# A change to a kernel

A Trainium2 kernel in raw Bass. Each change is traced through the code before it is run; then its result is given, and at the end why.

## The inputs

From the reference program:

~~~python
kernel_name = 'mk_decoder_preln_d4_seqx_r8_54ed21'
~~~

The reference program's inputs, by name, type and shape:

~~~text
x: float32 [4, 256, 256]
ctx_2048: float32 [4, 256, 256]
L0_attn_Wq: float32 [256, 512]
L0_attn_Wk: float32 [256, 256]
L0_attn_Wv: float32 [256, 256]
L0_attn_Wo: float32 [512, 256]
L0_ffn_up_kernel: float32 [256, 1024]
L0_ffn_up_bias: float32 [1024]
L0_ffn_down_kernel: float32 [1024, 256]
L0_ffn_down_bias: float32 [256]
L1_attn_ln1_g: float32 [256]
L1_attn_ln1_b: float32 [256]
L1_attn_ln2_g: float32 [256]
L1_attn_ln2_b: float32 [256]
L1_attn_tm_w: float32 [256]
L1_attn_tm_u: float32 [256]
L1_attn_tm_mu_r: float32 [256]
L1_attn_tm_mu_k: float32 [256]
L1_attn_tm_mu_v: float32 [256]
L1_attn_tm_Wr: float32 [256, 256]
L1_attn_tm_Wk: float32 [256, 256]
L1_attn_tm_Wv: float32 [256, 256]
L1_attn_tm_Wout: float32 [256, 256]
L1_attn_cm_mu_r: float32 [256]
L1_attn_cm_mu_k: float32 [256]
L1_attn_cm_Wr: float32 [256, 256]
L1_attn_cm_Wk: float32 [256, 256]
L1_attn_cm_Wv: float32 [256, 256]
L1_xattn_gamma: float32 []
L1_ffn_down_w: float32 [256, 128]
L1_ffn_down_b: float32 [128]
L1_ffn_up_w: float32 [128, 256]
L1_ffn_up_b: float32 [256]
L1_ffn_router_w: float32 [256, 8]
L1_ffn_router_b: float32 [8]
L1_ffn_shared_w1: float32 [128, 128]
L1_ffn_shared_b1: float32 [128]
L1_ffn_shared_w2: float32 [128, 128]
L1_ffn_shared_b2: float32 [128]
L1_ffn_core_w: float32 [256, 256]
L1_ffn_core_b: float32 [256]
L1_ffn_e0_w1: float32 [128, 128]
L1_ffn_e0_b1: float32 [128]
L1_ffn_e0_w2: float32 [128, 128]
L1_ffn_e0_b2: float32 [128]
L1_ffn_e1_w1: float32 [128, 256]
L1_ffn_e1_b1: float32 [256]
L1_ffn_e1_w2: float32 [256, 128]
L1_ffn_e1_b2: float32 [128]
L1_ffn_e2_w1: float32 [128, 384]
L1_ffn_e2_b1: float32 [384]
L1_ffn_e2_w2: float32 [384, 128]
L1_ffn_e2_b2: float32 [128]
L1_ffn_e3_w1: float32 [128, 512]
L1_ffn_e3_b1: float32 [512]
L1_ffn_e3_w2: float32 [512, 128]
L1_ffn_e3_b2: float32 [128]
L1_ffn_e4_w1: float32 [128, 128]
L1_ffn_e4_b1: float32 [128]
L1_ffn_e4_w2: float32 [128, 128]
L1_ffn_e4_b2: float32 [128]
L1_ffn_e5_w1: float32 [128, 256]
L1_ffn_e5_b1: float32 [256]
L1_ffn_e5_w2: float32 [256, 128]
L1_ffn_e5_b2: float32 [128]
L1_ffn_e6_w1: float32 [128, 384]
L1_ffn_e6_b1: float32 [384]
L1_ffn_e6_w2: float32 [384, 128]
L1_ffn_e6_b2: float32 [128]
L1_ffn_e7_w1: float32 [128, 512]
L1_ffn_e7_b1: float32 [512]
L1_ffn_e7_w2: float32 [512, 128]
L1_ffn_e7_b2: float32 [128]
L2_attn_wq: float32 [256, 256]
L2_attn_wk: float32 [256, 64]
L2_attn_wv: float32 [256, 64]
L2_attn_wo: float32 [256, 256]
L2_ffn_router_w: float32 [16, 256]
L2_ffn_w_gate: float32 [16, 256, 176]
L2_ffn_w_up: float32 [16, 256, 176]
L2_ffn_w_down: float32 [16, 176, 256]
L2_ffn_sh_gate: float32 [256, 704]
L2_ffn_sh_up: float32 [256, 704]
L2_ffn_sh_down: float32 [704, 256]
L2_ffn_sh_gate_w: float32 [256, 1]
L3_attn_wq: float32 [256, 256]
L3_attn_wk: float32 [256, 64]
L3_attn_wv: float32 [256, 64]
L3_attn_wo: float32 [256, 256]
L3_xattn_w: float32 [256]
L3_xattn_u: float32 [256]
L3_ffn_W_up: float32 [1024, 256]
L3_ffn_W_gate: float32 [1024, 256]
L3_ffn_W_down: float32 [256, 1024]
~~~

## The kernel

This version passes the check below. Parts that the changes do not touch are left out, as marked.

~~~python
from contextlib import ExitStack
import numpy as np
import concourse.bass as bass
from concourse import mybir
F32 = mybir.dt.float32
BF16 = mybir.dt.bfloat16
U32 = mybir.dt.uint32
ALU = mybir.AluOpType
ACT = mybir.ActivationFunctionType
AX = mybir.AxisListType.X
P = 128
B, T, D = 4, 256, 256
TT = B * T // P
KD = D // P
CH = 512
NCH = B * T // CH
# ... lines 17 to 41 left out
PARTS_Q = (0, 0, 1, 0, 1, 2, 1, 2)
PARTS_K = (0, 1, 0, 2, 1, 0, 2, 1)
NSTACK = {8: 8, 16: 6}
def columns(sizes):
    at, n = {}, 0
    for name, size in sizes.items():
        at[name] = (n, size)
# ... lines 49 to 53 left out
V_AT, V_N = columns(V_SIZES)
R_AT, R_N = columns(R_SIZES)
RING2 = 4
RINGG = 2
# ... lines 58 to 61 left out
C_AT, C_N = columns(C_SIZES)
# ... lines 63 to 65 left out
        at, n = C_AT[name]
# ... lines 67 to 71 left out
    for hd, paired in ((32, False), (8, True), (16, False)):
# ... lines 73 to 80 left out
        rows = np.zeros((P, r, 4))
# ... lines 82 to 96 left out
def build_decoder(nc, x, ctx, wa, wb, wl, w2f, vec, rowv, const, out):
    es = ExitStack()
    def sb(name, shape, dt=F32):
        return es.enter_context(nc.sbuf_tensor(name, shape, dt))
    def sem(name):
        return es.enter_context(nc.semaphore(name))
    X = sb("X", [P, TT, D])
    H = sb("H", [P, TT, D])
    HT = sb("HT", [P, KD, B * T])
    CX = sb("CX", [P, TT, D])
    CXT = sb("CXT", [P, KD, B * T])
    WA = sb("WA", [P, A_N])
    VEC = sb("VEC", [P, V_N])
# ... lines 110 to 115 left out
    PS = es.enter_context(nc.psum_tensor("PS", [P, 8, 512], F32))
    gate_rows = nc.dram_tensor("gate_rows", [E2 + 1, B * T], F32, kind="Internal").ap()
    q_parts, k_parts = (nc.dram_tensor(x, [3, D, B * T], BF16, kind="Internal").ap() for x in ("q_parts", "k_parts"))
    xq_parts, xk_parts = (nc.dram_tensor(x, [3, TT * P, D], BF16, kind="Internal").ap() for x in ("xq_parts", "xk_parts"))
    def part(store, at, name, k=None):
# ... lines 121 to 126 left out
    vv = lambda name: part(VEC, V_AT, name)
# ... lines 128 to 141 left out
    S = {n: sem(n) for n in names}
    done = dict.fromkeys(names, 0)
    def link(eng, ins, name):
        done[name] += 1
        ins.then_inc(S[name], 1)
        eng.wait_ge(S[name], done[name])
# ... lines 148 to 166 left out
            def _(dve):
                dve.tensor_copy(identb[:], ident)
                dve.tensor_scalar(maskb[:], cst("tril"), -1.0, -NEG, ALU.add, ALU.mult)
            @block.tensor
            def _(pe):
                pe.wait_ge(S["ctx_in"], 16)
                for g in range(TT // 2):
                    for k in range(KD):
                        for j in range(2):
                            last = pe.transpose(PS[:, g, k * 256 + j * P:k * 256 + (j + 1) * P],
                                                CX[:, 2 * g + j, k * P:(k + 1) * P], ident)
                    last.then_inc(S["ctx_turned"], 1)
            @block.scalar
            def _(act):
                for g in range(TT // 2):
                    act.wait_ge(S["ctx_turned"], g + 1)
                    act.activation(CXT[:, :, g * 256:(g + 1) * 256],
                                   PS[:, g, :].rearrange("p (k n) -> p k n", k=KD), ACT.Copy)
    def layernorm(src, dst, dstT=None, gain=None, shift=None, first=False, rows=None, pre=None, split=None):
        with ExitStack() as st:
# ... lines 187 to 189 left out
            std = st.enter_context(nc.sbuf_tensor("std" + tag, [P, TT], F32))
# ... lines 191 to 194 left out
            with nc.Block() as block:
# ... lines 196 to 253 left out
                if split is not None:
                    @block.gpsimd
                    def _(pool):
# ... lines 257 to 260 left out
                        for g in range(NG + 1):
                            if g < NG:
                                pool.wait_ge(S["part_h"], d["part_h"] + g + 1)
                                pool.tensor_tensor(split[1][:, g], dst[:, 2 * g:2 * g + 2, :], split[0][:, g, 0], ALU.subtract
                                                   ).then_inc(S["rest"], 1)
# ... lines 266 to 268 left out
                    def _(sp):
                        for g in range(NG):
                            split[2](sp, g, d)
# ... lines 272 to 298 left out
    def add_product(dst):
        def pre(dve, g):
            v = dst[:, 2 * g:2 * g + 2, :]
            link(dve, dve.tensor_tensor(v, v, PS[:, 2 * g:2 * g + 2, 0:D], ALU.add), "dve_chain")
        return pre
# ... lines 304 to 307 left out
            link(dve, dve.tensor_tensor(v, ps, v, ALU.add), "dve_chain")
# ... lines 309 to 311 left out
    def attention(hd, units, causal, scale, q_of, k_of, v_of, out_of, softcap=None, gamma=None,
# ... lines 313 to 318 left out
        with ExitStack() as st:
# ... lines 320 to 325 left out
            PR = tmp("PR", [P, 2, 2, 512])
            PT = tmp("PT", [P, 2, 2, 512])
# ... lines 328 to 350 left out
            with nc.Block() as block:
                if stack is not None:
                    @block.sync
                    def _(sp):
                        stack[3](sp)
                @block.gpsimd
                def _(pool):
# ... lines 358 to 365 left out
                    def batch(bb, last):
                        for u in range(units):
# ... lines 368 to 372 left out
                            pool.tensor_copy(QS[:, u % 2, :], q_of(bb, u)).then_inc(S["q_staged"], 1)
# ... lines 374 to 466 left out
                def _(dve):
                    dve.nop().then_inc(S["copied_a"], 1)
                    dve.nop().then_inc(S["heads_out"], 2)
                    def maxima(bb, i):
                        G = bb * NU + i
                        pr = i % 2
                        if softcap is not None:
                            dve.wait_ge(S["bias"], G + (1 + d["bias"]))
# ... lines 475 to 488 left out
                        dve.tensor_scalar(NB[:, pr], MX[:, pr], -scale, None, ALU.mult).then_inc(S["bias"], 1)
# ... lines 490 to 494 left out
                    def normalise(bb, u):
# ... lines 496 to 506 left out
                        ins.then_inc(S["heads_out"], 1)
# ... lines 508 to 527 left out
                def _(act):
                    act.nop().then_inc(S["copied_b"], 1)
                    act.nop().then_inc(S["exps"], 2)
                    def exps(bb, i):
# ... lines 532 to 534 left out
                        if softcap is not None:
                            act.wait_ge(S["scores"], G + (1 + 2 * npair + d["scores"]))
                            for m in range(2):
                                n = P * (m + 1) if causal else T
                                v = PR[:, pr, :, m * T:m * T + n]
                                ins = act.activation(v, PS[:, 2 * pr:2 * pr + 2, m * T:m * T + n], ACT.Tanh, scale=scale / softcap)
                                if m == 1:
                                    ins.then_inc(S["exps"], 1)
                            act.wait_ge(S["exps"], G + (3 + d["exps"]))
                            for m in range(2):
                                n = P * (m + 1) if causal else T
                                v = PR[:, pr, :, m * T:m * T + n]
                                ins = act.activation(v, v, ACT.Exp, scale=softcap)
                            ins.then_inc(S["bias"], 1)
                            return
                        act.wait_ge(S["bias"], G + (1 + d["bias"]))
                        for h in range(2):
                            for m in range(2):
                                n = P * (m + 1) if causal else T
                                ins = act.activation(PR[:, pr, h, m * T:m * T + n], PS[:, 2 * pr + h, m * T:m * T + n],
                                                     ACT.Exp, bias=NB[:, pr, 2 * h + m:2 * h + m + 1], scale=scale)
                        ins.then_inc(S["exps"], 1)
# ... lines 557 to 578 left out
    def project(w, nq, hd, QT, KT, V, arrived=None, split=None, first=None):
# ... lines 580 to 583 left out
        work = [(w["q"], w["qp"], QT, j, c) for j in range(nq) for c in range(NCH)]
        work += [(w["k"], w["kp"], KT, j, c) for j in range(2) for c in range(NCH)]
        if split is not None:
            work = [(a, ap, to, j, c) for c in range(NCH) for (a, ap, to, j, c2) in work if c2 == c]
        NW = len(work) // NCH
        with ExitStack() as st:
            tag = str(nc.next_id())
            if split is not None:
                SPL = st.enter_context(nc.sbuf_tensor("SPL" + tag, [P, NW, 3, CH], BF16))
            RC = st.enter_context(nc.sbuf_tensor("RC" + tag, [P, 2, CH], F32))
            RS = st.enter_context(nc.sbuf_tensor("RS" + tag, [P, 2, CH], F32))
            ROT, REST = RC, RS
            with nc.Block() as block:
                @block.tensor
                def _(pe):
                    if arrived is not None:
                        pe.wait_ge(*arrived)
# ... lines 601 to 616 left out
                def _(dve):
                    if first is not None:
                        first(dve)
                    for n, (_, _, dst, j, c) in enumerate(work):
                        dve.wait_ge(S["proj"], d["proj"] + n + 1)
                        if split is not None and n >= 2:
                            dve.wait_ge(S["part_l"], d["part_l"] + n - 1)
# ... lines 624 to 629 left out
                        if split is None:
                            dve.tensor_tensor(dst[:, j, c * CH:(c + 1) * CH], RC[:, n % 2], RS[:, n % 2], ALU.add)
                        else:
                            dve.tensor_tensor(ROT[:, n % 2], RC[:, n % 2], RS[:, n % 2], ALU.add).then_inc(S["rope_sum"], 1)
                if split is not None:
                    @block.gpsimd
                    def _(pool):
                        for n in range(len(work)):
                            spl = SPL[:, n % NW]
                            pool.wait_ge(S["rope_sum"], d["rope_sum"] + n + 1)
                            pool.wait_ge(S["part_h"], d["part_h"] + n + 1)
                            pool.tensor_tensor(REST[:, n % 2], ROT[:, n % 2], spl[:, 0], ALU.subtract).then_inc(S["rest"], 1)
                            pool.wait_ge(S["part_m"], d["part_m"] + n + 1)
# ... lines 643 to 649 stand in the diff
                        spl = SPL[:, n % NW]
                        if n >= NW:
                            act.wait_ge(S["parts_out"], d["parts_out"] + 16 * NW)
                        act.wait_ge(S["rope_sum"], d["rope_sum"] + n + 1)
# ... lines 654 to 659 stand in the diff
        done["proj"] += len(work)
        done["rope_cos"] += len(work)
        done["rope_sin"] += len(work)
        done["v_proj"] += TT
        done["v_out"] += TT
        if split is not None:
            for name in ("rope_sum", "part_h", "rest", "part_m", "part_l"):
                done[name] += len(work)
    def fetch_parts(sp, hd, dst, src, order, name):
        for base in range(2 if hd == 8 else 1):
            for j in range(NSTACK[hd]):
# ... lines 671 to 680 stand in the diff
            SK = s2.enter_context(nc.sbuf_tensor(f"SK{layer}", [P, nbase, 4, B * T], BF16))
            rows = nbase * NSTACK[hd] * hd
            at0 = dict(done)
            NR = nbase * NSTACK[hd] * 2 * 16
            def fetch(sp, c):
                cs = slice(c * CH, (c + 1) * CH)
                if hd == 8:
                    half = lambda a, which, u: a[which, u * P:(u + 1) * P, cs]
                    q_src = lambda which, u: half(q_parts, which, u).rearrange("(a d) t -> d a t", d=hd)
                    k_src = lambda which, u: half(k_parts, which, u).rearrange("(s r d) t -> d s r t", r=r, d=hd)[:, :, 0]
                else:
                    q_src = lambda which, base: q_parts[which, :, cs].rearrange("(a d) t -> d a t", d=hd)
# ... lines 693 to 713 stand in the diff
            def arrivals(bb):
                c = bb * T // CH if isinstance(bb, int) else 1
                return [(f"stacked{c}", at0[f"stacked{c}"] + NR)]
            per = nq // 2
            def queries(b, u, s, quad, lo, n):
                blk = s * r + quad if hd == 8 else (4 * u + s) * r + quad
                return SQ[0:rows, blk, bass.ds(b * T + lo, n)]
            def keys(b, u, s, quad, lo, n):
                a = SK[0:rows, u, s] if hd == 8 else SK[0:rows, 0, 2 * u + s // 2]
                return a[:, bass.ds(b * T + lo, n)]
            attention(hd, nq, True, scale, q_of=None, k_of=None,
                      v_of=lambda b, u, n: V[:, 2 * b + n, (u // per) * P:(u // per + 1) * P],
                      out_of=lambda b, u: (QT[:, u, bass.ds(b * T, T)], None),
# ... lines 727 to 733 stand in the diff
            QT = st.enter_context(nc.sbuf_tensor(f"QT{layer}", [P, nq, B * T], F32))
            KT = st.enter_context(nc.sbuf_tensor(f"KT{layer}", [P, 2, B * T], F32))
            V = st.enter_context(nc.sbuf_tensor(f"V{layer}", [P, TT, D], F32))
            project(w, nq, hd, QT, KT, V, arrived)
            per = nq // 2
            attention(hd, nq, True, scale,
                      q_of=lambda b, u: QT[:, u, bass.ds(b * T, T)],
                      k_of=lambda b, u: KT[:, u // per, bass.ds(b * T, T)],
# ... lines 742 to 747 stand in the diff
                  k_of=lambda b, u: CX[:, 2 * b + u, :],
                  v_of=lambda b, u, n: CXT[:, n, bass.ds((2 * b + u) * P, P)],
                  out_of=lambda b, u: (X[:, 2 * b + u, :], True), gamma=gamma)
    def quantise_fp4():
        raw = WA[:, A_AT["upT0"][0]:A_AT["upT0"][0] + 4096]
        n = 2048
        tag = str(nc.next_id())
        with ExitStack() as st:
            def tmp(name, shape, dt=F32):
                return st.enter_context(nc.sbuf_tensor(name + tag, shape, dt))
            AB, SG, LO, HI = (tmp(x, [P, n]) for x in ("AB", "SG", "LO", "HI"))
            am, pw, iv = (tmp(x, [P, n // 32]) for x in ("am", "pw", "iv"))
            grp = lambda a: a[:].rearrange("p (g w) -> p g w", w=32)
            wide = lambda a: a[:].rearrange("p (g w) -> p g w", w=1).to_broadcast([P, n // 32, 32])
            d = dict(done)
            with nc.Block() as block:
                @block.scalar
                def _(act):
# ... lines 766 to 770 left out
                    for g in range(8):
                        act.wait_ge(S["turned"], d["turned"] + g + 1)
                        if g < 4:
                            k, f = g // 2, 4 * (g % 2)
                            dst = wA("up0", KD)[:, k, f * P:(f + 4) * P]
# ... lines 776 to 801 left out
                @block.tensor
                def _(pe):
                    upT, dnT = wA("upT0", 8), wA("dnT0", KD)
                    for g in range(8):
                        pe.wait_ge(S["dve_mark"], d["dve_mark"] + 1 + g // 4)
                        for j in range(4):
                            if g < 4:
                                src = upT[:, 4 * (g % 2) + j, (g // 2) * P:(g // 2 + 1) * P]
                            else:
                                f = 2 * (g - 4) + j // 2
                                src = dnT[:, j % 2, f * P:(f + 1) * P]
                            last = pe.transpose(PS[:, g, j * P:(j + 1) * P], src, ident)
                        last.then_inc(S["turned"], 1)
# ... lines 815 to 821 stand in the diff
        with ExitStack() as st:
            def tmp(name, shape, dt=F32):
                return st.enter_context(nc.sbuf_tensor(name + tag, shape, dt))
            AO = tmp("AO", [P, NCH, CH])
            MO = tmp("MO", [P, NCH, CH])
            HO = tmp("HO", [P, NCH, CH])
            with nc.Block() as block:
                if load is not None:
                    @block.sync
                    def _(sp):
                        load(sp, d)
# ... lines 833 to 839 stand in the diff
                            pe.wait_ge(S[name], d[name] + NCH * (i - 1) + c + 1)
                        for half, w in enumerate((up, gate) if two else (up,)):
                            for k in range(KD):
                                last = pe.matmul(PS[:, 2 * c + half, :], w(i, k), HT[:, k, c * CH:(c + 1) * CH],
                                                 start=k == 0, stop=k == KD - 1)
                        last.then_inc(S["up_ps"], 1)
                    def go_down(i, c):
                        src, name = (HO, "pool_mark") if gates is not None else (MO, "mult_out") if two else (AO, "act_out")
                        pe.wait_ge(S[name], d[name] + NCH * i + c + 1)
                        for j in range(TPC):
                            t = c * TPC + j
                            last = pe.matmul(PS[:, 4 + t // 2, (t % 2) * D:(t % 2 + 1) * D], src[:, c, j * P:(j + 1) * P],
                                             down(i), start=i == 0 and t % 2 == 0, stop=i == n - 1,
                                             skip_group_check=True)
                        last.then_inc(S["down_ps"], 1)
                    for c in range(NCH):
                        go_up(0, c)
                    for i in range(n):
                        for c in range(NCH):
# ... lines 859 to 862 left out
                def _(act):
                    for i in range(n):
                        for c in range(NCH):
                            act.wait_ge(S["up_ps"], d["up_ps"] + NCH * i + c + 1)
                            if i >= 1:
                                name = "mult_out" if two else "down_ps"
                                act.wait_ge(S[name], d[name] + NCH * (i - 1) + c + 1)
                            if two:
                                ins = act.activation(AO[:, c], PS[:, 2 * c, :], ACT.Silu,
                                                     scale=1.0 if scales is None else scales[:, 0:1])
                            else:
                                ins = act.activation(AO[:, c], PS[:, 2 * c, :], ACT.Gelu_apprx_tanh, bias=bias[:, i:i + 1])
                            ins.then_inc(S["act_out"], 1)
                if two:
                    @block.vector
                    def _(dve):
                        for i in range(n):
                            for c in range(NCH):
                                dve.wait_ge(S["act_out"], d["act_out"] + NCH * i + c + 1)
                                if i >= 1:
                                    name = "pool_mark" if gates is not None else "down_ps"
                                    dve.wait_ge(S[name], d[name] + NCH * (i - 1) + c + 1)
                                if scales is None:
                                    ins = dve.tensor_tensor(MO[:, c], PS[:, 2 * c + 1, :], AO[:, c], ALU.mult)
                                else:
# ... lines 888 to 893 stand in the diff
                        row = rv("b_dn0").rearrange("p (a n) -> p a n", a=1).to_broadcast([P, TT, D])
                        pool.tensor_tensor(X[:], X[:], row, ALU.add).then_inc(S["pool_mark"], 1)
                if gates is not None:
                    @block.gpsimd
                    def _(pool):
                        for i in range(n):
                            for c in range(NCH):
                                pool.wait_ge(S["mult_out"], d["mult_out"] + NCH * i + c + 1)
                                if c == 0:
                                    pool.wait_ge(S[f"g_slot{i % RINGG}"], 32 * (i // RINGG + 1))
                                if i >= 1:
                                    pool.wait_ge(S["down_ps"], d["down_ps"] + NCH * (i - 1) + c + 1)
                                pool.tensor_tensor(HO[:, c], MO[:, c], gates(i)[:, c * CH:(c + 1) * CH],
                                                   ALU.mult).then_inc(S["pool_mark"], 1)
            for name, k in (("up_ps", NCH * n), ("down_ps", NCH * n), ("act_out", NCH * n),
                            ("mult_out", NCH * n if two else 0),
                            ("pool_mark", NCH * n if gates is not None else 1 if bias is not None else 0)):
                done[name] += k
    def mixing():
        tag = str(nc.next_id())
        st = ExitStack()
        def tmp(name, shape, dt=F32):
            return st.enter_context(nc.sbuf_tensor(name + tag, shape, dt))
# ... lines 917 to 920 left out
        RR = tmp("RR", [P, KD, B * T])
# ... lines 922 to 946 left out
            def _(dve):
                dve.memset(AP_[:, :, :, 0:1], 0.0)
                dve.tensor_scalar(us[:], vv("u"), -float(np.log(1e-8)), None, ALU.add)
        layernorm(H, N, to_padded, vv("ln1_g"), vv("ln1_b"))
        d = dict(done)
        with nc.Block() as block:
            @block.vector
            def _(dve):
                link(dve, dve.tensor_tensor(DF[:], cur, prev, ALU.subtract), "dve_chain")
                for n, mu in enumerate(("mu_r", "mu_k", "mu_v")):
                    mix(dve, d, n, mu)
                for m, (j, c) in enumerate(halves):
                    dve.wait_ge(S["act_out"], d["act_out"] + NHV + m + 1)
                    link(dve, dve.tensor_tensor(piece(RR, j, c), piece(RR, j, c), piece(EK, j, c), ALU.mult), "dve_chain")
                for m, (j, c) in enumerate(halves):
                    dve.wait_ge(S["up_ps"], d["up_ps"] + 2 * NHV + m + 1)
                    dve.tensor_tensor(piece(RR, j, c), piece(RR, j, c), PS[:, m, :], ALU.mult)
            @block.tensor
            def _(pe):
                products(pe, d, 0, wA("wr", KD), 0)
                products(pe, d, 1, wA("wk", KD), 4)
                products(pe, d, 2, wA("wv", KD), 0, "act_out")
            @block.scalar
            def _(act):
                for n in range(2):
                    for m, (j, c) in enumerate(halves):
                        act.wait_ge(S["up_ps"], d["up_ps"] + n * NHV + m + 1)
                        act.activation(piece((RR, EK)[n], j, c), PS[:, 4 * n + m, :], ACT.Sigmoid,
                                       **({"bias": us[:, j:j + 1]} if n else {})).then_inc(S["act_out"], 1)
# ... lines 976 to 978 left out
        layernorm(H, N, to_padded, vv("ln2_g"), vv("ln2_b"), pre=add_product(H),
                  rows=(lambda k, t: RR[:, k, t * P:(t + 1) * P], lambda k: wA("wout", KD)[:, k, :], KD))
# ... lines 981 to 983 left out
            def _(dve):
                link(dve, dve.tensor_tensor(DF[:], cur, prev, ALU.subtract), "dve_chain")
                for n, mu in enumerate(("cmu_k", "cmu_r")):
                    mix(dve, d, n, mu)
                for m, (j, c) in enumerate(halves):
                    dve.wait_ge(S["act_out"], d["act_out"] + m + 1)
                    dve.tensor_tensor(piece(EK, j, c), piece(EK, j, c), PS[:, m, :], ALU.mult)
            @block.tensor
            def _(pe):
                products(pe, d, 0, wA("ck", KD), 0)
                pe.wait_ge(S["dve_mark"], d["dve_mark"] + 2 * KD)
                for t in range(TT):
                    for k in range(KD):
                        last = pe.matmul(PS[:, 4 + t // 2, (t % 2) * D:(t % 2 + 1) * D], flat(XM[:, 1, k])[:, t * P:(t + 1) * P],
                                         wA("cr", KD)[:, k, :], start=k == 0, stop=k == KD - 1)
                    if t % 2:
                        last.then_inc(S["up_ps"], 1)
            @block.scalar
            def _(act):
                for m, (j, c) in enumerate(halves):
                    act.wait_ge(S["up_ps"], d["up_ps"] + m + 1)
                    act.activation(piece(EK, j, c), PS[:, m, :], ACT.Relu).then_inc(S["act_out"], 1)
                for g in range(TT // 2):
                    act.wait_ge(S["up_ps"], d["up_ps"] + NHV + g + 1)
                    act.activation(N[:, 2 * g:2 * g + 2, :], PS[:, 4 + g, :].rearrange("p (t n) -> p t n", t=2), ACT.Sigmoid)
# ... lines 1009 to 1018 left out
    def route(E, extra, weights, logits_of, gates_of, G, GT):
# ... lines 1020 to 1022 left out
        with ExitStack() as st:
# ... lines 1024 to 1029 left out
            with nc.Block() as block:
                @block.tensor
                def _(pe):
                    for t in range(TT):
                        for k in range(KD):
                            last = pe.matmul(PS[:, 0, t * EW:(t + 1) * EW], HT[:, k, t * P:(t + 1) * P], weights[:, k, :],
                                             start=k == 0, stop=k == KD - 1)
                    last.then_inc(S["pe_mark"], 1)
                    pe.wait_ge(S["gates"], d["gates"] + 1)
                    for t in range(TT):
                        last = pe.transpose(PS[0:EW, 1 + t // 4, (t % 4) * P:(t % 4 + 1) * P], G[:, t, :], ident)
                    last.then_inc(S["turned"], 1)
                @block.scalar
                def _(act):
                    act.wait_ge(S["dve_mark"], d["dve_mark"] + 1)
                    act.activation(PRB[:], PRB[:], ACT.Exp).then_inc(S["act_mark"], 1)
                    if extra:
                        ps = PS[:, 0, 0:TT * EW].rearrange("p (t e) -> p t e", e=EW)
                        act.activation(G[:, :, E:EW], ps[:, :, E:EW], ACT.Sigmoid).then_inc(S["act_mark"], 1)
                    else:
                        act.wait_ge(S["dve_mark"], d["dve_mark"] + 2)
                        act.activation(LG[:], LG[:], ACT.Exp).then_inc(S["act_mark"], 1)
                @block.vector
                def _(dve):
# ... lines 1054 to 1058 left out
                    dve.tensor_tensor(PRB[:], LG[:], wide(r1), ALU.subtract).then_inc(S["dve_mark"], 1)
# ... lines 1060 to 1080 left out
    def experts1():
# ... lines 1082 to 1084 left out
        with ExitStack() as st:
# ... lines 1086 to 1094 left out
            HA = tmp("HA", [P, 4, CH])
            HB = tmp("HB", [P, 4, CH])
# ... lines 1097 to 1102 left out
            def gates_of(dve, L, PRB, RK, LG, r1, r2, wide, d):
                L(dve.tensor_reduce(r2[:], PRB[:], AX, ALU.max))
                dve.tensor_tensor(LG[:], PRB[:], wide(r2), ALU.subtract).then_inc(S["dve_mark"], 1)
# ... lines 1106 to 1109 left out
                dve.tensor_tensor(G[:], LG[:], wide(r2), ALU.mult).then_inc(S["gates"], 1)
# ... lines 1111 to 1114 left out
            with nc.Block() as block:
                @block.sync
                def _(sp):
                    sp.dma_start(gate_rows[0:E1, :], GT[0:E1, :]).then_inc(S["gates_sent"], 16)
                    sp.wait_ge(S["gates_sent"], d["gates_sent"] + 16)
                    sp.dma_start(GB[:], gate_rows[0:E1, :].rearrange("(a e) n -> a e n", a=1).to_broadcast([P, E1, B * T])
                                 ).then_inc(S["gates_back"], 16)
                @block.tensor
                def _(pe):
# ... lines 1124 to 1128 left out
                    def go_up(n):
# ... lines 1130 to 1133 left out
                        pe.matmul(PS[:, n % 2, :], w, GH[:, c * CH:(c + 1) * CH], start=True, stop=True).then_inc(S["up_ps"], 1)
# ... lines 1135 to 1164 left out
                def _(act):
                    for c in range(NCH):
                        act.wait_ge(S["proj"], d["proj"] + c + 1)
                        act.activation(GH[:, c * CH:(c + 1) * CH], PS[:, 2 + c, :], ACT.Gelu,
                                       bias=vv("b_down1")).then_inc(S["act_mark"], 1)
                    act.activation(gb1[:], vv("b1"), ACT.Gelu).then_inc(S["act_mark"], 1)
                    act.activation(GX, HT[:], ACT.Gelu).then_inc(S["act_mark"], 1)
                    for n, (f, c) in enumerate(work):
# ... lines 1173 to 1176 left out
                        act.activation(HA[:, n % 4, :], PS[:, n % 2, :], ACT.Gelu, bias=b).then_inc(S["act_out"], 1)
                @block.gpsimd
                def _(pool):
                    for i, name in enumerate(("b_up1", "b_core")):
                        row = rv(name).rearrange("p (a n) -> p a n", a=1).to_broadcast([P, TT, D])
                        if i:
                            pool.wait_ge(S["pool_mark"], d["pool_mark"] + 1)
                        pool.tensor_tensor(X[:], X[:], row, ALU.add).then_inc(S["pool_mark"], 1)
                @block.vector
                def _(dve):
# ... lines 1187 to 1189 left out
                    for n, (f, c) in enumerate(work):
# ... lines 1191 to 1198 left out
                        ins.then_inc(S["mult_out"], 1)
# ... lines 1200 to 1203 left out
                    dve.wait_ge(S["down_ps"], d["down_ps"] + len(work))
# ... lines 1205 to 1207 left out
                    for t in range(TT):
                        dve.wait_ge(S["o_proj"], d["o_proj"] + t + 1)
                        dve.tensor_tensor(X[:, t, :], X[:, t, :], PS[:, t % 4, 0:D], ALU.add).then_inc(S["x_added"], 1)
# ... lines 1211 to 1214 left out
    def experts2():
        tag = str(nc.next_id())
        with ExitStack() as st:
# ... lines 1218 to 1222 left out
            GR = tmp("GR", [P, RINGG, B * T])
            def logits_of(dve, L, LG, ps):
                L(dve.tensor_copy(LG[:], ps))
            def gates_of(dve, L, PRB, RK, LG, r1, r2, wide, d):
# ... lines 1227 to 1231 left out
                dve.tensor_tensor(G[:, :, 0:E2], LG[:], wide(r2), ALU.mult).then_inc(S["gates"], 1)
            route(E2, 1, wL("router2", KD), logits_of, gates_of, G, GT)
            def load(sp, d):
                sp.dma_start(gate_rows[:, :], GT[0:E2 + 1, :]).then_inc(S["gates_sent"], 16)
                def weights(i):
                    if i >= RING2:
                        sp.wait_ge(S["down_ps"], d["down_ps"] + NCH * (i - RING2 + 1))
                    sp.dma_start(W2[:, i % RING2, :], w2f[i]).then_inc(S[f"w_slot{i % RING2}"], 16)
                def gates(i):
                    if i >= RINGG:
                        sp.wait_ge(S["pool_mark"], d["pool_mark"] + NCH * (i - RINGG + 1))
# ... lines 1243 to 1254 left out
            mlp(NI2, up=lambda i, k: chunk(i, 0)[:, k * P:(k + 1) * P], gate=lambda i, k: chunk(i, 1)[:, k * P:(k + 1) * P],
                down=lambda i: chunk(i, 2), mode="silu", load=load, gates=lambda i: GR[:, i % RINGG, :])
            done["gates_sent"] += 16
    def wkv_scan():
# ... lines 1259 to 1261 left out
        with ExitStack() as st:
            def tmp(name, shape, dt=F32):
                return st.enter_context(nc.sbuf_tensor(name + tag, shape, dt))
            O, PN, QN = (tmp(x, [P, NS, T + 1]) for x in ("O", "PN", "QN"))
            A2, E2_, EV, A1 = (tmp(x, [P, NS, T]) for x in ("A2", "E2", "EV", "A1"))
            K = HT[:].rearrange("p k (b t) -> p (k b) t", t=T)
            V = CXT[:].rearrange("p k (b t) -> p (k b) t", t=T)
# ... lines 1269 to 1271 left out
            with nc.Block() as block:
                @block.vector
                def _(dve):
# ... lines 1275 to 1278 left out
                    for s in range(NS):
                        k = s // B
                        ins = dve.tensor_tensor_scan(O[:, s, 1:T + 1], w[:, k:k + 1].to_broadcast([P, T]), K[:, s, :], -1e38,
                                                     ALU.add, ALU.max)
                    L(ins)
                    dve.tensor_tensor(E2_[:], K, new(O), ALU.subtract).then_inc(S["dve_mark"], 1)
                    for k in range(KD):
                        ins = dve.scalar_tensor_tensor(half(A2, k), half(old(O), k), w[:, k:k + 1], half(new(O), k),
                                                       ALU.add, ALU.subtract)
                    ins.then_inc(S["dve_mark"], 1)
# ... lines 1289 to 1291 left out
                    for s in range(NS):
                        dve.tensor_tensor_scan(PN[:, s, 1:T + 1], A2[:, s, :], EV[:, s, :], 0.0, ALU.mult, ALU.add)
                        ins = dve.tensor_tensor_scan(QN[:, s, 1:T + 1], A2[:, s, :], E2_[:, s, :], 0.0, ALU.mult, ALU.add)
                    L(ins)
                    for k in range(KD):
                        ins = dve.scalar_tensor_tensor(half(EV, k), half(K, k), u[:, k:k + 1], half(old(O), k), ALU.add, ALU.max)
                    L(ins)
                    dve.tensor_tensor(A1[:], old(O), EV[:], ALU.subtract).then_inc(S["dve_mark"], 1)
                    for k in range(KD):
                        ins = dve.scalar_tensor_tensor(half(E2_, k), half(K, k), u[:, k:k + 1], half(EV, k), ALU.add, ALU.subtract)
                    ins.then_inc(S["dve_mark"], 1)
# ... lines 1303 to 1316 left out
                def _(act):
                    for n, a in enumerate((E2_, A2, A1, E2_)):
                        act.wait_ge(S["dve_mark"], d["dve_mark"] + n + 1)
                        act.activation(a[:], a[:], ACT.Exp).then_inc(S["act_mark"], 1)
                @block.tensor
                def _(pe):
                    pe.wait_ge(S["dve_mark"], d["dve_mark"] + 5)
                    for g in range(TT // 2):
                        for j in range(2):
                            for k in range(KD):
                                last = pe.transpose(PS[:, g, j * D + k * P:j * D + (k + 1) * P],
                                                    A2[:, k * B + g, j * P:(j + 1) * P], ident)
                        last.then_inc(S["turned"], 1)
# ... lines 1330 to 1332 left out
    def ternary(SC):
        d = dict(done)
        tag = str(nc.next_id())
        with ExitStack() as st:
            def tmp(name, shape, dt=F32):
                return st.enter_context(nc.sbuf_tensor(name + tag, shape, dt))
# ... lines 1339 to 1342 left out
            with nc.Block() as block:
                @block.scalar
                def _(act):
                    for j, w in enumerate(mats):
                        if j == 0:
                            act.wait_ge(S["late_in"], 16)
                        if j == 2:
                            act.wait_ge(S["dve_mark"], d["dve_mark"] + 1)
                        act.activation(AB[:, j % 2], w, ACT.Abs).then_inc(S["act_mark"], 1)
                @block.tensor
                def _(pe):
                    pe.wait_ge(S["dve_mark"], d["dve_mark"] + 3)
                    pe.matmul(PS[:, 0, 0:3], cst("ones"), rs[:, 0:3], start=True, stop=True).then_inc(S["pe_mark"], 1)
                @block.vector
                def _(dve):
                    L = lambda ins: link(dve, ins, "dve_chain")
                    for j in range(3):
                        dve.wait_ge(S["act_mark"], d["act_mark"] + j + 1)
                        dve.tensor_reduce(rs[:, j:j + 1], AB[:, j % 2], AX, ALU.add).then_inc(S["dve_mark"], 1)
                    dve.wait_ge(S["dve_mark"], d["dve_mark"] + 3)
                    dve.wait_ge(S["pe_mark"], d["pe_mark"] + 1)
                    L(dve.tensor_scalar(SC[:, 0:3], PS[:, 0, 0:3], 1.0 / (F3 * D), 1e-8, ALU.mult, ALU.add))
                    L(dve.tensor_scalar(th[:, 0, 0:3], SC[:, 0:3], 0.5, None, ALU.mult))
                    L(dve.tensor_scalar(th[:, 1, 0:3], SC[:, 0:3], -0.5, None, ALU.mult))
                    for j, w in enumerate(mats):
                        L(dve.tensor_scalar(AB[:, 0], w, th[:, 1, j:j + 1], None, ALU.is_lt))
                        L(dve.scalar_tensor_tensor(w, w, th[:, 0, j:j + 1], AB[:, 0], ALU.is_gt, ALU.subtract))
            done["act_mark"] += 3
            done["dve_mark"] += 3
            done["pe_mark"] += 1
    load_all()
# ... lines 1374 to 1379 stand in the diff
                                  "v": wA("v0", KD), "o": wA("o0", 4)}, 4, 32, D ** -0.5, softcap=50.0,
                              arrived=(S["a_in"], 16))
        finish(*left)
        turn_context()
        cross_attention(32)
        quantise_fp4()
        layernorm(X, H, to_HT)
        up0 = wA("up0", KD)
        dn0 = wA("dn0", 8)
        with nc.Block() as block:
# ... lines 1390 to 1397 stand in the diff
            @block.sync
            def _(sp):
                sp.dma_start(WA[:, 0:L_N], wl).then_inc(S["late_in"], 16)
        cross_attention(32, gamma=rv("gamma"))
        layernorm(X, H, to_HT)
        experts1()
        wb_store.close()
# ... lines 1405 to 1412 stand in the diff
        left = stacked_attention(3, {"q": wL("q3", KD), "qp": wL("qp3", KD), "k": wL("k3", KD), "kp": wL("kp3", KD),
                                  "v": wL("v3", KD), "o": wL("o3", KD)}, 2, 16, 0.25)
        finish(*left, dstT=to_HT)
        wkv_scan()
        SC = sb("SC", [P, 4])
        ternary(SC)
        layernorm(X, H, to_HT)
        up3, gate3, dn3 = wL("up3", KD), wL("gate3", KD), wL("dn3", 8)
        mlp(F3 // P, up=lambda i, k: up3[:, k, i * P:(i + 1) * P], gate=lambda i, k: gate3[:, k, i * P:(i + 1) * P],
            down=lambda i: dn3[:, i, :], mode="silu", scales=SC)
        with nc.Block() as block:
            @block.vector
            def _(dve):
                for g in range(TT // 2):
                    v = X[:, 2 * g:2 * g + 2, :]
                    ps = PS[:, 4 + g, :].rearrange("p (t n) -> p t n", t=2)
                    dve.scalar_tensor_tensor(v, ps, SC[:, 2:3], v, ALU.mult, ALU.add).then_inc(S["x_added"], 1)
            @block.sync
            def _(sp):
                half = TT // 2
                for h in range(2):
                    sp.wait_ge(S["x_added"], done["x_added"] + 2 * (h + 1))
                    sp.dma_start(tok(out)[:, h * half:(h + 1) * half, :], X[:, h * half:(h + 1) * half, :]
                                 ).then_inc(S["out_done"], 16)
                sp.wait_ge(S["out_done"], 32)
# ... lines 1438 to 1449 left out
def gqa(wq, wk, wv, wo, hd, group, paired):
    if hd == 32:
        order = [2 * (4 * kb + s) + r for kb in range(2) for r in range(2) for s in range(4)]
# ... lines 1453 to 1458 left out
def layout(i):
# ... lines 1460 to 1474 left out
    gate, up = wide(n["L2_ffn_w_gate"], n["L2_ffn_sh_gate"]), wide(n["L2_ffn_w_up"], n["L2_ffn_sh_up"])
    down = np.concatenate([n["L2_ffn_w_down"].reshape(-1, D), n["L2_ffn_sh_down"], np.zeros((pad, D), np.float32)])
# ... lines 1477 to 1498 left out
~~~

## The check

Each version is built for the chip and then run in the instruction-level simulator with its race detector on. The run must end, and the outputs must be finite and agree with the reference within bounds. A version can fail by a data race, a semaphore race, a deadlock, NaN or inf, wrong values, a read of memory that it has not written, or a refusal by the build. The simulator fills memory that was never written with NaN and refuses most reads of bytes that still belong to an earlier tile.

## Change 1, to the kernel above

~~~diff
--- before.py
+++ after.py
@@ -643,7 +643,7 @@
                             pool.tensor_tensor(spl[:, 2], REST[:, n % 2], spl[:, 1], ALU.subtract).then_inc(S["part_l"], 1)
                     @block.sync
                     def _(sp):
-                        split(sp, SPL, d)
+                        split[1](sp, d)
                 @block.scalar
                 def _(act):
                     for n in range(len(work) if split is not None else 0):
@@ -654,6 +654,10 @@
                         act.activation(spl[:, 0], ROT[:, n % 2], ACT.Copy).then_inc(S["part_h"], 1)
                         act.wait_ge(S["rest"], d["rest"] + n + 1)
                         act.activation(spl[:, 1], REST[:, n % 2], ACT.Copy).then_inc(S["part_m"], 1)
+                        if n:
+                            split[0](act, SPL, d, n - 1)
+                    if split is not None:
+                        split[0](act, SPL, d, len(work) - 1)
                     for t in range(TT):
                         act.wait_ge(S["v_proj"], d["v_proj"] + t + 1)
                         act.activation(V[:, t, :], PS[:, 4 + t % 2, 0:D], ACT.Copy).then_inc(S["v_out"], 1)
@@ -671,10 +675,9 @@
                 at = 64 * base + hd * j
                 sp.dma_start(dst(base)[at:at + hd], src(order[j], base)).then_inc(S[name], 16)
     def stacked_attention(layer, w, nq, hd, scale, arrived=None):
-        st = ExitStack()
-        QT = st.enter_context(nc.sbuf_tensor(f"QT{layer}", [P, nq, B * T], F32))
-        V = st.enter_context(nc.sbuf_tensor(f"V{layer}", [P, TT, D], F32))
+        QT = HT
         with ExitStack() as s2:
+            V = s2.enter_context(nc.sbuf_tensor(f"V{layer}", [P, TT, D], F32))
             r = 32 // hd
             nbase = 2 if hd == 8 else 1
             SQ = s2.enter_context(nc.sbuf_tensor(f"SQ{layer}", [P, D // hd // nbase, B * T], BF16))
@@ -693,21 +696,21 @@
                     k_src = lambda which, base: k_parts[which, :, cs].rearrange("(a b d) t -> d a b t", a=4, d=hd)[:, :, 0]
                 fetch_parts(sp, hd, lambda u: SK[:, u, :, cs], k_src, PARTS_K, f"stacked{c}")
                 fetch_parts(sp, hd, lambda u: SQ[:, :, cs], q_src, PARTS_Q, f"stacked{c}")
-            def split(sp, SPL, d):
-                NW = nq + 2
-                for c in range(NCH):
-                    for n in range(NW):
-                        dst, j = (q_parts, n) if n < nq else (k_parts, n - nq)
-                        sp.wait_ge(S["part_l"], d["part_l"] + c * NW + n + 1)
-                        sp.dma_start(dst[:, j * P:(j + 1) * P, c * CH:(c + 1) * CH].rearrange("a p t -> p a t"), SPL[:, n]
-                                     ).then_inc(S["parts_out"], 16)
-                    sp.wait_ge(S["parts_out"], d["parts_out"] + 16 * NW * (c + 1))
-                    if c == 0:
-                        fetch(sp, 0)
+            NW = nq + 2
+            def send(act, SPL, d, n):
+                c, j = n // NW, n % NW
+                dst, j2 = (q_parts, j) if j < nq else (k_parts, j - nq)
+                act.wait_ge(S["part_l"], d["part_l"] + n + 1)
+                act.dma_start(dst[:, j2 * P:(j2 + 1) * P, c * CH:(c + 1) * CH].rearrange("a p t -> p a t"), SPL[:, j]
+                              ).then_inc(S["parts_out"], 16)
+            def split(sp, d):
+                sp.wait_ge(S["parts_out"], d["parts_out"] + 16 * NW)
+                fetch(sp, 0)
+                sp.wait_ge(S["parts_out"], d["parts_out"] + 16 * NW * NCH)
             def zeros(dve):
                 dve.memset(SK[64:128, 0], 0.0)
                 dve.memset(SK[0:64, 1], 0.0)
-            project(w, nq, hd, QT, None, V, arrived, split, zeros if hd == 8 else None)
+            project(w, nq, hd, None, None, V, arrived, (send, split), zeros if hd == 8 else None)
             done["parts_out"] += 16 * NCH * (nq + 2)
             def rest(sp):
                 fetch(sp, 1)
@@ -727,7 +730,7 @@
                       stack=(queries, keys, arrivals, rest))
             for c in range(NCH):
                 done[f"stacked{c}"] += NR
-        return st, add_product(X), (lambda k, t: QT[:, k, t * P:(t + 1) * P], lambda k: w["o"][:, k, :], nq)
+        return ExitStack(), add_product(X), (lambda k, t: QT[:, k, t * P:(t + 1) * P], lambda k: w["o"][:, k, :], nq)
     def self_attention(layer, w, nq, hd, scale, softcap=None, arrived=None):
         st = ExitStack()
         if True:
@@ -742,6 +745,15 @@
                       v_of=lambda b, u, n: V[:, 2 * b + n, (u // per) * P:(u // per + 1) * P],
                       out_of=lambda b, u: (QT[:, u, bass.ds(b * T, T)], None), softcap=softcap)
         return st, add_product(X), (lambda k, t: QT[:, k, t * P:(t + 1) * P], lambda k: w["o"][:, k, :], nq)
+    def stacked_cross(hd, SQ, SK, after):
+        r = 32 // hd
+        rows = NSTACK[hd] * hd
+        at = lambda a: a[0:rows].rearrange("p n c -> p (n c)")
+        head = lambda b, u, s, q, lo, n: bass.ds(((2 * b + u) * 8 + s * r + q) * D + lo, n)
+        attention(hd, 2, False, float(hd) ** -0.5, q_of=None, k_of=None,
+                  v_of=lambda b, u, n: CXT[:, n, bass.ds((2 * b + u) * P, P)],
+                  out_of=lambda b, u: (X[:, 2 * b + u, :], True),
+                  stack=(lambda *a: at(SQ)[:, head(*a)], lambda *a: at(SK)[:, head(*a)], *after))
     def cross_attention(hd, gamma=None):
         attention(hd, 2, False, float(hd) ** -0.5,
                   q_of=lambda b, u: H[:, 2 * b + u, :],
@@ -815,7 +827,7 @@
             done["act_mark"] += 4
             done["dve_mark"] += 2
             done["turned"] += 8
-    def mlp(n, up, gate, down, mode, bias=None, scales=None, load=None, gates=None):
+    def mlp(n, up, gate, down, mode, bias=None, scales=None, load=None, gates=None, beside=None):
         two = mode == "silu"
         d = dict(done)
         tag = str(nc.next_id())
@@ -833,7 +845,7 @@
                 @block.tensor
                 def _(pe):
                     def go_up(i, c):
-                        if load is not None and c == 0:
+                        if gates is not None and c == 0:
                             pe.wait_ge(S[f"w_slot{i % RING2}"], 16 * (i // RING2 + 1))
                         if i >= 1:
                             name = "mult_out" if two else "act_out"
@@ -888,6 +900,10 @@
                                     ins = dve.scalar_tensor_tensor(MO[:, c], PS[:, 2 * c + 1, :], scales[:, 1:2],
                                                                    AO[:, c], ALU.mult, ALU.mult)
                                 ins.then_inc(S["mult_out"], 1)
+                if beside is not None:
+                    @block.vector
+                    def _(dve):
+                        beside(dve)
                 if bias is not None:
                     @block.gpsimd
                     def _(pool):
@@ -1374,6 +1390,58 @@
     def finish(st, pre, rows, **norm):
         layernorm(X, H, pre=pre, rows=rows, **norm)
         st.close()
+    def cross16(left):
+        hd = 16
+        NR = 16 * NSTACK[hd]
+        with ExitStack() as cs:
+            SQ, SK = (cs.enter_context(nc.sbuf_tensor(x, [P, TT * P // hd, D], BF16)) for x in ("SQX", "SKX"))
+            at0 = dict(done)
+            def fetch(sp, g, dst, src, order):
+                blk = slice(g * 2 * P // hd, (g + 1) * 2 * P // hd)
+                fetch_parts(sp, hd, lambda _: dst[:, blk],
+                            lambda which, _: src[which, g * 2 * P:(g + 1) * 2 * P, :].rearrange("(a d) c -> d a c", d=hd),
+                            order, f"stacked{g}")
+            with ExitStack() as ss:
+                SPL = ss.enter_context(nc.sbuf_tensor("SPLX", [P, TT // 2, 3, 2, D], BF16))
+                REST = CX[:].rearrange("p (g t) d -> p g t d", t=2)
+                def send(sp, g, d):
+                    fetch(sp, g, SK, xk_parts, PARTS_K)
+                    sp.wait_ge(S["part_l"], d["part_l"] + g + 1)
+                    for t in range(2):
+                        sp.dma_start(xq_parts[:, (2 * g + t) * P:(2 * g + t + 1) * P, :].rearrange("a p c -> p a c"),
+                                     SPL[:, g, :, t]).then_inc(S["parts_out"], 16)
+                    if g == TT // 2 - 1:
+                        sp.wait_ge(S["parts_out"], d["parts_out"] + 16 * TT)
+                        fetch(sp, 0, SQ, xq_parts, PARTS_Q)
+                st, pre, rows = left
+                layernorm(X, H, pre=pre, rows=rows, split=(SPL, REST, send))
+                done["parts_out"] += 16 * TT
+            st.close()
+            def rest(sp):
+                for g in range(1, TT // 2):
+                    fetch(sp, g, SQ, xq_parts, PARTS_Q)
+            def arrivals(bb):
+                batches = [bb] if isinstance(bb, int) else range(2, B)
+                return [(f"stacked{g}", at0[f"stacked{g}"] + 2 * NR) for g in batches]
+            stacked_cross(hd, SQ, SK, (arrivals, rest))
+            for g in range(TT // 2):
+                done[f"stacked{g}"] += 2 * NR
+    def context_parts():
+        st = ExitStack()
+        SPL = st.enter_context(nc.sbuf_tensor("SPLC", [P, 3, TT, D], BF16))
+        REST = st.enter_context(nc.sbuf_tensor("RESTC", [P, TT, D], F32))
+        def vector(dve):
+            L = lambda ins: link(dve, ins, "dve_chain")
+            L(dve.tensor_copy(SPL[:, 0], CX[:]))
+            L(dve.tensor_tensor(REST[:], CX[:], SPL[:, 0], ALU.subtract))
+            L(dve.tensor_copy(SPL[:, 1], REST[:]))
+            dve.tensor_tensor(SPL[:, 2], REST[:], SPL[:, 1], ALU.subtract).then_inc(S["part_l"], 1)
+        def sync(sp, d):
+            sp.wait_ge(S["part_l"], d["part_l"] + 1)
+            for k in range(3):
+                sp.dma_start(xk_parts[k].rearrange("(t p) c -> p t c", p=P), SPL[:, k]).then_inc(S["parts_out"], 16)
+            sp.wait_ge(S["parts_out"], d["parts_out"] + 48)
+        return st, vector, sync
     def layers():
         layernorm(X, H, to_HT, first=True)
         left = self_attention(0, {"q": wA("q0", KD), "qp": wA("qp0", KD), "k": wA("k0", KD), "kp": wA("kp0", KD),
@@ -1390,8 +1458,12 @@
             @block.gpsimd
             def _(pool):
                 pool.wait_ge(S["b_in"], 64)
+        st, vector, sync = context_parts()
         mlp(F0 // P, up=lambda i, k: up0[:, k, i * P:(i + 1) * P], gate=None, down=lambda i: dn0[:, i, :], mode="gelu",
-            bias=vv("b_up0"))
+            bias=vv("b_up0"), load=sync, beside=vector)
+        st.close()
+        done["part_l"] += 1
+        done["parts_out"] += 48
         layernorm(X, H, pre=add_sums())
         finish(*mixing())
         with nc.Block() as block:
@@ -1405,8 +1477,7 @@
         layernorm(X, H, to_HT)
         left = stacked_attention(2, {"q": wL("q2", KD), "qp": wL("qp2", KD), "k": wL("k2", KD), "kp": wL("kp2", KD),
                                   "v": wL("v2", KD), "o": wL("o2", KD)}, 2, 8, 8 ** -0.5, arrived=(S["late_in"], 16))
-        finish(*left)
-        cross_attention(16)
+        cross16(left)
         layernorm(X, H, to_HT)
         experts2()
         layernorm(X, H, to_HT, pre=add_sums())
~~~

### Trace

Step 1. The hunks in order.
- `project`: sync now runs `split[1](sp, d)`. The scalar loop gains `split[0](act, SPL, d, n - 1)` under `if n:`, plus one call after the loop. Touches `SPL`, `part_l`, `parts_out`.
- `stacked_attention` opening: `QT = HT`, and `V` moves into `s2`.
- `send`/`split`: the stores of the parts go to the scalar queue. Sync waits on `parts_out`, fetches chunk 0, then waits for the total.
- Return value: an empty `ExitStack()`.
- `stacked_cross`: new, 96-row operands from `SQ` and `SK`.
- `mlp`: new `beside`; the `w_slot` wait now depends on `gates`.
- `cross16` and `context_parts`: new. Touch `SQX`, `SKX`, `SPLX`, `CX` as `REST`, `SPLC`, `RESTC`, `xq_parts`, `xk_parts`, `stacked0..3`, `parts_out`, `part_l`.
- `layers`: calls the new pieces; `cross_attention(16)` goes.

Step 2. Does the scalar loop in `project` still make progress? For layer 2, nq = 2, so `NW = len(work) // NCH` = 8 // 2 = 4, and n runs 0..7. The order in one trip is: `if n >= NW: act.wait_ge(S["parts_out"], d["parts_out"] + 16 * NW)`, the wait on `rope_sum`, the activation with `part_h`, the wait on `rest`, the activation with `part_m`, then `if n: split[0](act, SPL, d, n - 1)`.
- n = 0: nothing is sent.
- n = 1: `send(0)` waits `part_l` >= d+1, then issues a DMA that adds 16.
- n = 2: `send(1)`.
- n = 3: `send(2)`. Three DMAs are issued, so `parts_out` can reach d + 48.
- n = 4: the first instruction is the wait for d + 64. `send(3)` stands at the end of this same trip, behind that wait.

Step 3. Could anything else supply the missing 16? Each former store sat on sync: `sp.wait_ge(S["part_l"], ...)` followed by `sp.dma_start(...).then_inc(S["parts_out"], 16)` for all four n of the chunk. Those lines are removed. The new sync code in this block begins with `sp.wait_ge(S["parts_out"], d["parts_out"] + 16 * NW)`, so it also waits for d + 64 and increments only `stacked0` afterwards. The vector and gpsimd lines printed increment `rope_sum`, `rest`, `part_l`. The fourth send belongs to scalar alone, and scalar runs its own stream in order, so the wait at n = 4 precedes it.

Step 4. Is the base value perhaps lower than the real count, which would let the wait pass? Before layer 2, `context_parts` issues three DMAs of 16, and `done["parts_out"] += 48` follows the mlp. Actual value and `d` agree at 48. The need is 48 + 64 = 112; the reachable value is 48 + 48 = 96. The base gives no slack, and both scalar and sync stay blocked.

Step 5. Do earlier new parts run, so that this point is reached? In layer 0, `mlp` has `load=sync`, `gates=None`. The tensor engine does not wait on `w_slot` because the test is now `gates is not None`. `vector` uses `link` after the copy, the subtraction and the second copy, so each reader of `SPL` or `REST` follows a semaphore; the last subtraction increments `part_l` once. `sync` waits d + 1, issues three DMAs, and waits for 48. No other vector body is registered in gelu mode. `CX` was already read by `turn_context`, so its load is complete. That block ends.

Step 6. Space there: `SPLC` 3·8·256·2 = 12288 B, `RESTC` 8192 B, `AO`/`MO`/`HO` 12288 B, together 32768 B. `quantise_fp4` holds `AB`, `SG`, `LO`, `HI` at 8192 B each plus small tiles, which is already more. No new peak.

Step 7. `QT = HT`. `project` reads `HT` in its own block, and attention writes it in a later one. With nq = 2 the shape [P, 2, 1024] matches. In layer 3, `finish(*left, dstT=to_HT)` reads tile columns of `HT` for the row product and later writes them. The printed `rows` and `pre` forms suggest the write of a group depends on its own normalisation, though the layernorm body is left out. `dst` as `None` is indexed only under `if split is None` in the printed lines.

Step 8. `cross16` space: `SQX` and `SKX` are 64·256·2 = 32768 B each, `SPLX` 12288 B, in all 77824 B. The old layer 2 projection held `QT` 8192, `V` 8192, `SQ` 32768, `SK` 16384, `SPL` 12288, `RC`/`RS` 8192, in all 86016 B. The layernorm temporaries are partly unseen; growth seems absent.

Step 9. `cross16` counts. Each fetch issues 6 DMAs, 96 increments; `SK` and `SQ` give 192 per g, equal to `2 * NR`. `send` issues 8 stores, 128 = `16 * TT`, waited for in full before `SPLX` is freed. Head index ((2b+u)·8 + 2s + q) reaches 63 of 64 blocks. `REST` over `CX` overwrites data whose last other use, `cross_attention(32, gamma=...)`, is over, and the keys come from `xk_parts`. The semaphore list holding `stacked2` and `stacked3` is left out, as are the loop bounds that decide which batches are symbolic.

Step 10. Would a partial-count hazard on `parts_out` matter first? The sync wait for d + 64 precedes any chunk 1 store only because scalar waits for the same value, so no later DMA could fill the count. That closes as a race; what remains is the stall.

Step 11. Weighing. The stall of steps 2 to 4 holds on every schedule: at n = 4 scalar waits for four stores of which it has issued three, and the fourth is its own later instruction. It comes at layer 2, before `cross16`, and layer 3 would repeat it. No certain fault precedes it in printed code. The forecast is a deadlock.

Verdict before the run: it deadlocks (chance of passing: 3 in 100).

### Result

The version deadlocked.

~~~text
DeadlockException: Deadlock detected!
simulate(): machine quiescent with 44 timeline(s) still parked — deadlock:
  core 0 I-5635: parked on SemWait { wait: SyncWait { sync_type: semaphore, id: 140, ant_name: Some("v_out"), wait_mode: sem_ge_imm, wait_value: Some(9), wait_reg: None }, receive_overhead_ns: 29 }
  core 0 I-5698: parked on SemWait { wait: SyncWait { sync_type: semaphore, id: 162, ant_name: Some("part_l"), wait_mode: sem_ge_imm, wait_value: Some(6), wait_reg: None }, receive_overhead_ns: 7 }
[cut]
~~~

## Trying a fix

Steps 2 to 4 found this: the scalar queue waits before its own fourth send. With layer 0's counts, `part_l` 6 is 1 + 6 - 1, the vector wait at n = 6, and `v_out` 9 is layer 2's first V copy. Send 3 must precede the `parts_out` wait.

~~~diff
--- before.py
+++ after.py
@@ -650,4 +650,6 @@
                         spl = SPL[:, n % NW]
                         if n >= NW:
+                            if n == NW:
+                                split[0](act, SPL, d, n - 1)
                             act.wait_ge(S["parts_out"], d["parts_out"] + 16 * NW)
                         act.wait_ge(S["rope_sum"], d["rope_sum"] + n + 1)
@@ -655,5 +657,5 @@
                         act.wait_ge(S["rest"], d["rest"] + n + 1)
                         act.activation(spl[:, 1], REST[:, n % 2], ACT.Copy).then_inc(S["part_m"], 1)
-                        if n:
+                        if n % NW:
                             split[0](act, SPL, d, n - 1)
                     if split is not None:
~~~

At n = 4 the fourth store is issued before the wait for 64 more. Its `part_l` needs only `part_m` of trip 3, already issued, so no new cycle forms. Every piece is still sent once, and chunk 1's stores follow the scalar wait, so neither wait on `parts_out` can count them early. Layer 3 shares the cure. The remaining risk is `cross16`, never reached before, whose normalisation and attention bodies are partly left out. Chance of passing: 82 in 100.

The patched version passed the check.

The run confirms that issuing the fourth store before the scalar wait ends the stall, in layer 3 too, and that `cross16` passes the check; the patched version was not run on a chip. It cures the fault. No needless order is added, because that wait needs the fourth store, and so its `part_l`, anyway. The printed part of the message shows neither wait on `parts_out`, and the line that waits on `v_out` is left out; the vector wait on `part_l` fits a scalar queue stopped at n = 4. `n == NW` and `n % NW` suit `NCH` = 2: with three chunks send 7 would be left out at n = 8, and the wait would have to be counted per chunk.

## Why change 1 failed

The deciding rule is that an engine runs its stream in order, so it cannot pass a wait that only its own later instruction satisfies. Before the change the four stores stood on sync, while scalar only waited for them, so scalar's wait held back none of the issues it counted. A chip would hang too; the Trainium skill's "Debugging Trainium Hangs" names unsatisfiable semaphore waits as a cause.

The trace in hindsight. The forecast was right, for the right cause; steps 2 to 4 decided it and hold. Step 11's remark that layer 3 would repeat the stall was not run in the failing version. Step 7 rested on the layernorm body, step 8 on unseen temporaries, and step 9 left the semaphore list and batch bounds open. The failing run did not reach layer 2's attention or `cross16`; the patched version contains them unchanged and passed, which settles those doubts for the build and the simulator only. Step 10's reason is false where it puts the sync wait before any chunk 1 store: nothing orders sync's wait against those stores. Its conclusion that there is no race holds, in the patched order too: chunk 1's stores are issued after scalar's wait, so their increments come after the four that the sync wait counts.

To carry over. When DMA issues, or other increments, move into the stream of an engine that waits on their semaphore, count those that precede that wait in the engine's own order, above all when each issue is delayed by one trip.
